# A change to a kernel

A Trainium2 kernel in raw Bass. Each change is traced through the code before it is run; then its result is given, and at the end why.

## The inputs

From the reference program:

~~~python
kernel_name = 'mk_xattn_ffn_d2_seqx_r4_020f58'
~~~

The reference program's inputs, by name, type and shape:

~~~text
x: float32 [4, 512, 512]
ctx_512: float32 [4, 512, 128]
L0_xattn_W_k: float32 [128, 128]
L0_xattn_b_k: float32 [128]
L0_xattn_ln_gamma: float32 [512]
L0_xattn_ln_beta: float32 [512]
L0_ffn_rn_pre1: float32 [512]
L0_ffn_rn_pre2: float32 [512]
L0_ffn_rn_post1: float32 [512]
L0_ffn_rn_post2: float32 [512]
L0_ffn_rn_post: float32 [512]
L0_ffn_w_gate: float32 [512, 2048]
L0_ffn_w_up: float32 [512, 2048]
L0_ffn_w_down: float32 [2048, 512]
L0_ffn_router_w: float32 [512, 8]
L0_ffn_router_scale: float32 [512]
L0_ffn_per_expert_scale: float32 [8]
L0_ffn_we_gate: float32 [8, 512, 256]
L0_ffn_we_up: float32 [8, 512, 256]
L0_ffn_we_down: float32 [8, 256, 512]
L1_xattn_q_norm_w: float32 [512]
L1_xattn_k_norm_w: float32 [128]
L1_xattn_w_out: float32 [512, 512]
L1_ffn_w_gate: float32 [2048, 512]
L1_ffn_w_up: float32 [2048, 512]
L1_ffn_w_down: float32 [512, 2048]
~~~

## The kernel

This version passes the check below. Parts that the changes do not touch are left out, as marked.

~~~python
from contextlib import ExitStack
import concourse.bass as bass
from concourse import mybir
ALU = mybir.AluOpType
ACT = mybir.ActivationFunctionType
AX = mybir.AxisListType
F32 = mybir.dt.float32
F32R = mybir.dt.float32r
BF16 = mybir.dt.bfloat16
P = 128
CREDIT = 2
LEAD = 4
def two_layers(nc, x_in, ctx_in, ctxT_in, wkT_in, bk_in, gamma_in, beta_in, ffn_w_in, rn_pre_in, rn_post_in,
              router_in, router_scale_in, expert_scale_in, q_w_in, k_w_in, woT_in, cos_in, sin_in, out):
    B, S, D = x_in.shape
    C = ctx_in.shape[2]
    NT = B * S // P
    TB = S // P
    KD = D // P
# ... lines 20 to 23 left out
    E = router_in.shape[1]
    HT = ffn_w_in.shape[0] // 3
    STEPS = HT * B
    SIM_SCALE = float(D) ** -0.5
# ... lines 28 to 30 left out
    with ctx:
        def sem(name):
            return ctx.enter_context(nc.semaphore(name))
        def sb(name, shape, dt=F32, scope=None):
            return (scope or ctx).enter_context(nc.sbuf_tensor(name, shape, dt))
        ps = ctx.enter_context(nc.psum_tensor("ps", [P, 8, 512], F32))
        x = sb("x", [P, NT, D])
        ident = sb("ident", [P, P])
        identb = sb("identb", [P, P], BF16)
        maskb = sb("maskb", [P, P], BF16)
        bst = sb("bst", [P, NT, 6])
        mv = sb("mv", [P, NT, 2])
        vv = sb("vv", [P, NT])
        sd = sb("sd", [P, NT])
        r0 = sb("r0", [P, NT])
        r1 = sb("r1", [P, NT])
        rs = sb("rs", [P, NT])
        nmr = sb("nmr", [P, NT])
        xt_scope = ExitStack()
        xTh = sb("xTh", [P, KD, NT * P], F32R, xt_scope)
        xTl = sb("xTl", [P, KD, NT * P], F32R, xt_scope)
        xn = sb("xn", [P, 2, D], F32, xt_scope)
        a_scope = ExitStack()
        gammaB = sb("gammaB", [P, D], F32, a_scope)
        betaB = sb("betaB", [P, D], F32, a_scope)
        bk = sb("bk", [P, 1], F32, a_scope)
        wk32 = sb("wk32", [P, C], F32, a_scope)
        wkh = sb("wkh", [P, C], F32R, a_scope)
        wkl = sb("wkl", [P, C], F32R, a_scope)
        cT32 = sb("cT32", [P, S], F32, a_scope)
        cTh = sb("cTh", [P, S], F32R, a_scope)
        cTl = sb("cTl", [P, S], F32R, a_scope)
        kvf = sb("kvf", [P, S], F32, a_scope)
        kvTh = sb("kvTh", [P, B, S], F32R, a_scope)
        kvTl = sb("kvTl", [P, B, S], F32R, a_scope)
        kvh = sb("kvh", [P, NT, C], F32R, a_scope)
# ... lines 67 to 73 stand in the diff
        mxa = sb("mxa", [P, NT], F32, a_scope)
        nma = sb("nma", [P, NT], F32, a_scope)
        sma = sb("sma", [P, NT], F32, a_scope)
        rca = sb("rca", [P, NT], F32, a_scope)
        a_scope.close()
# ... lines 79 to 85 stand in the diff
        wl = sb("wl", [P, 2, 3, D], F32R, f_scope)
        act_o = sb("act_o", [P, 2, S], F32, f_scope)
        hid = sb("hid", [P, 2, S], F32, f_scope)
# ... lines 89 to 94 stand in the diff
        rws = sb("rws", [P, KD, E], F32, f_scope)
        rwh = sb("rwh", [P, KD, E], F32R, f_scope)
        rwl = sb("rwl", [P, KD, E], F32R, f_scope)
        pesB = sb("pesB", [P, E], F32, f_scope)
        desc = sb("desc", [P, E], F32, f_scope)
        lg, lg2, key, oh1, oh2 = (sb("r_" + n, [P, NT, E], F32, f_scope) for n in ("lg", "lg2", "key", "oh1", "oh2"))
# ... lines 101 to 155 left out
        aff_dram = nc.dram_tensor("aff_dram", (E, NT * P), F32, kind="Internal").ap()
        def sems(*names):
            return [sem(n) for n in names]
        phase_done, consts_ready = sems("phase_done", "consts_ready")
        x_loaded = sems(*(f"x_loaded{b}" for b in range(B)))
        stored = sems(*(f"stored{b}" for b in range(B)))
        small_loaded, ctxT_loaded = sems("small_loaded", "ctxT_loaded")
        dve_chain, act_chain, pool_chain = sems("dve_chain", "act_chain", "pool_chain")
        root_asked, root_done = sems("root_asked", "root_done")
# ... lines 165 to 172 stand in the diff
            "aff_ready", "aff_turned", "aff_copied", "aff_stored", "acc_zero", "aff_asked", "aff_exp")
        w_loaded = sems("w_loaded0", "w_loaded1")
        aff_loaded = sems(*(f"aff_loaded{b}" for b in range(B)))
        w_high, w_low, gate_done, up_done, out_done = sems("w_high", "w_low", "gate_done", "up_done", "out_done")
        act_ready, aff_applied, hid_ready, hid_high, hid_low, acc_added = sems(
            "act_ready", "aff_applied", "hid_ready", "hid_high", "hid_low", "acc_added")
        squares_ready, g_parts, g_sum, g_added = sems("squares_ready", "g_parts", "g_sum", "g_added")
        xr_loaded = sems(*(f"xr_loaded{i}" for i in range(4)))
        b_loaded, k_ready, k_turned, k_high, k_low, k_spun, wo_high, wo_low = sems(
            "b_loaded", "k_ready", "k_turned", "k_high", "k_low", "k_spun", "wo_high", "wo_low")
        u_ready, qa_ready, qb_ready, qs_ready, q_turned, q_high, q_low = sems(
            "u_ready", "qa_ready", "qb_ready", "qs_ready", "q_turned", "q_high", "q_low")
        k_stored, kt_loaded, rows_scaled = sems("k_stored", "kt_loaded", "rows_scaled")
        q_high_stored = sems("q_high_stored0", "q_high_stored1")
        q_low_stored = sems("q_low_stored0", "q_low_stored1")
        qt_loaded = sems(*(f"qt_loaded{t}" for t in range(TB)))
        s_done, min_ready, exp_done, rinv_ready, p_turned, p_copied_act, p_copied_dve, pv_done, o_done, rt_copied, attn_ready = sems(
            "s_done", "min_ready", "exp_done", "rinv_ready", "p_turned", "p_copied_act", "p_copied_dve", "pv_done", "o_done",
            "rt_copied", "attn_ready")
        attn_high, attn_low, proj_done, proj_added, vb_ready = sems("attn_high", "attn_low", "proj_done", "proj_added", "vb_ready")
        block = ctx.enter_context(nc.Block())
        ENGINES = 5
        LN_EPS, RMS0_EPS, RMS1_EPS = 1e-5, 1e-6, 1e-5
# ... lines 196 to 227 left out
        ACT_PER_SEQ, DVE_PER_SEQ = (sum(k[0] < NU for k in keys) for keys in (ACT_KEYS, DVE_KEYS))
        def bank_of(steps, i):
            before = 0 if steps is FIRST else LAG
            return 4 + (before + sum(s_[0] in ("turn", "project") for s_ in steps[:i])) % 2
        def count(b, per_seq, k):
# ... lines 233 to 238 stand in the diff
        def step_no(part, i, j):
            return i * (2 * B) + (part * STEPS + j)
        def next_tile(part, i, j, chain_end):
            k = j // B + 1
            if j % B == 0:
                return None
            if isinstance(i, int) and 2 * i + k >= HT:
                if chain_end:
                    return None
                return part + 1, i * 2 + (part * HT + k), k % 2
            return part, i * 2 + (part * HT + k), k % 2
# ... lines 250 to 265 stand in the diff
            load(rw32[:, :, :], router_in.rearrange("(k p) e -> p k e", p=P)).then_inc(small_loaded, 16)
            load(rsc[:, :], router_scale_in).then_inc(small_loaded, 16)
            load(pesB[:, :], expert_scale_in.broadcast_to((P, E))).then_inc(small_loaded, 16)
            for q in range(2):
                load(raw[:, q, :, :], ffn_w_in[q]).then_inc(w_loaded[q], 16)
            sp.wait_ge(aff_copied, 1)
            load(aff_dram, lgT).then_inc(aff_stored, 16)
            def stream(part, i):
                for q in range(2):
                    sp.wait_ge(w_low, i * 6 + 3 * (part * HT + q + 1))
                    load(raw[:, q, :, :], ffn_w_in[bass.ds(i * 2 + (part * HT + q + 2), 1)].rearrange("o p m n -> p (o m) n")).then_inc(w_loaded[q], 16)
# ... lines 277 to 279 left out
            for b in range(B):
                load(affB[:, b, :], aff_dram[0:1, b * S:(b + 1) * S].broadcast_to((P, S))).then_inc(aff_loaded[b], 16)
            for q in range(2):
                sp.wait_ge(w_low, 3 * (HT - 2 + q) + 3)
                load(raw[:, q, :, :], ffn_w_in[HT + q]).then_inc(w_loaded[q], 16)
            with sp.Fori(0, HT // 2 - 1) as i:
                stream(1, i)
                for b in range(B):
                    sp.wait_ge(aff_applied, step_no(0, i, B + b + 1))
                    load(affB[:, b, :], aff_dram[bass.ds(i + 1, 1), b * S:(b + 1) * S].broadcast_to((P, S))).then_inc(aff_loaded[b], 16)
            end_phase(sp, 2)
            for k in range(3):
                load(postB[:, k, :], rn_post_in[k:k + 1, :].broadcast_to((P, D))).then_inc(small_loaded, 16)
            for t in range(NT):
                if t >= 4:
                    sp.wait_ge(g_added, t - 3)
                load(xr[:, t % 4, :], x_dram[:, t, :]).then_inc(xr_loaded[t % 4], 16)
            end_phase(sp, 3)
            load(V[:, :, :], ctx_in.rearrange("b (t p) c -> p (b t) c", p=P)).then_inc(b_loaded, 16)
            load(cosB[:, :, :], cos_in.rearrange("(t p) c -> p t c", p=P)).then_inc(b_loaded, 16)
            load(sinB[:, :, :], sin_in.rearrange("(t p) c -> p t c", p=P)).then_inc(b_loaded, 16)
            for k in range(2):
                load(qwB[:, k, :], q_w_in[k:k + 1, :].broadcast_to((P, D))).then_inc(b_loaded, 16)
                load(kwB[:, k, :], k_w_in[k:k + 1, :].broadcast_to((P, C))).then_inc(b_loaded, 16)
            load(wo32[:, :, :], woT_in.rearrange("(k p) n -> p k n", p=P)).then_inc(b_loaded, 16)
            for b in range(B):
                sp.wait_ge(k_high, b + 1)
                load(k_dram[0, b].bitcast(F32), th[:, b % 2, :].bitcast(F32)).then_inc(k_stored, 16)
                sp.wait_ge(k_low, b + 1)
                load(k_dram[1, b].bitcast(F32), tl[:, b % 2, :].bitcast(F32)).then_inc(k_stored, 16)
                sp.wait_ge(k_stored, 32 * (b + 1))
                sp.sem_inc(k_spun, 1)
            for t in range(NT):
                sp.wait_ge(q_high, t + 1)
                load(q_dram[0, t].bitcast(F32), th[:, t % 2, :].bitcast(F32)).then_inc(q_high_stored[t % 2], 16)
                sp.wait_ge(q_low, t + 1)
                load(q_dram[1, t].bitcast(F32), tl[:, t % 2, :].bitcast(F32)).then_inc(q_low_stored[t % 2], 16)
# ... lines 317 to 321 left out
            for q in range(2):
                load(raw[:, q, :, :], ffn_w_in[2 * HT + q]).then_inc(w_loaded[q], 16)
            with sp.Fori(0, HT // 2 - 1) as i:
                stream(2, i)
            for b in range(B):
                sp.wait_ge(acc_added, 3 * STEPS - B + b + 1 + CREDIT)
                load(out[b].rearrange("(t p) d -> p t d", p=P), x[:, TB * b:TB * b + TB, :]).then_inc(stored[b], 16)
# ... lines 329 to 331 left out
        def _(pool):
            chained = [0]
            def link(ins):
                chained[0] += 1
                ins.then_inc(pool_chain, 1)
                pool.wait_ge(pool_chain, chained[0])
            link(nc.gpsimd.memset(ident[:, :], 1.0))
            link(nc.gpsimd.affine_select(out=ident[:, :], in_=ident[:, :], compare_op=ALU.is_equal, fill=0.0, base=0,
                                         pattern=[[-1, P]], channel_multiplier=1))
            link(nc.gpsimd.tensor_copy(identb[:, :], ident[:, :]))
# ... lines 342 to 347 stand in the diff
            pool.wait_ge(x_spilled, 16)
            pool.wait_ge(xn_ready, 2 * NT)
            nc.gpsimd.memset(accM[:, :, :], 0.0).then_inc(acc_zero, 1)
            pool.wait_ge(aff_stored, 16)
            nc.gpsimd.memset(accD[:, :, :], 0.0).then_inc(acc_zero, 1)
            end_phase(pool, 2)
            for t in range(NT):
                pool.wait_ge(g_parts, t + 1)
                nc.gpsimd.tensor_tensor(out=tc_[:, t, :], in0=ta[:, t % 2, :], in1=tb[:, t % 2, :], op=ALU.add).then_inc(g_sum, 1)
            end_phase(pool, 3)
# ... lines 358 to 367 left out
            for t in range(NT):
# ... lines 369 to 375 left out
                nc.gpsimd.tensor_tensor(out=qv[:, :, H2:HD], in0=uv[:, :, 0:H2], in1=sv[:, :, H2:HD], op=ALU.mult).then_inc(qb_ready, 1)
# ... lines 377 to 387 left out
        def _(pe):
            mm, turn = nc.tensor.matmul, nc.tensor.transpose
            def three(out_ap, ah, al, bh, bl, start, stop):
                mm(out_ap, ah, bh, start=start, stop=False)
                mm(out_ap, ah, bl, start=False, stop=False)
                return mm(out_ap, al, bh, start=False, stop=stop)
            def prep(k):
                for t in range(NT):
                    pe.wait_ge(xn_ready, NT * k + t + 1)
                    if t >= 2:
                        pe.wait_ge(xt_low, NT * k + t - 1)
                    for d in range(KD):
                        last = turn(ps[:, t % 2, d * P:(d + 1) * P], xn[:, t % 2, d * P:(d + 1) * P], ident[:, :])
                    last.then_inc(xt_turned, 1)
# ... lines 402 to 431 left out
                for j in range(2 * B):
                    if j < 2 * B - 1 or not chain_end:
                        gate_up(part, HT // 2 - 1, j + 1)
                    down(part, HT // 2 - 1, j)
            pe.wait_ge(consts_ready, 1)
# ... lines 437 to 468 stand in the diff
                bs = slice(b * S, (b + 1) * S)
                for d in range(KD):
                    last = three(ps[0:E, 4 + b, :], rwh[:, d, :], rwl[:, d, :], xTh[:, d, bs], xTl[:, d, bs], d == 0, d == KD - 1)
            last.then_inc(lg_done, 1)
            pe.wait_ge(lg_copied, 1)
            for t in range(NT):
                last = turn(ps[:, 2, t * E:(t + 1) * E], lgT[:, t // TB, t % TB * P:(t % TB + 1) * P], ident[0:E, 0:E])
# ... lines 476 to 523 left out
            def wait_copied(b, n, kt):
                if kt % 2:
                    pe.wait_ge(p_copied_dve, count(b, DVE_PER_SEQ, DVE_KEYS.index((n, kt)) + 1))
                else:
                    pe.wait_ge(p_copied_act, count(b, ACT_PER_SEQ, ACT_KEYS.index((n, kt)) + 1))
# ... lines 529 to 534 left out
            def values(b, n, kt):
# ... lines 536 to 545 left out
                if end_of_unit(n, kt):
                    pe.wait_ge(rinv_ready, count(b, NU, n + 1))
                    turn(ps[:, 6 + n % 2, P:2 * P], rE[:, n % 4, :, :].rearrange("p h c -> p (h c)"), ident[:, :]).then_inc(o_done, 1)
# ... lines 549 to 574 left out
            pe.wait_ge(xt_low, 3 * NT)
            ffn(2, True, True)
        @block.scalar
        def _(act):
            func = nc.scalar.activation
            chained, roots = [0], [0]
            def link(ins):
                chained[0] += 1
                ins.then_inc(act_chain, 1)
                act.wait_ge(act_chain, chained[0])
            def root():
                roots[0] += 1
                act.wait_ge(root_asked, roots[0])
                func(sd[:, :], vv[:, :], ACT.Sqrt).then_inc(root_done, 1)
            def prep(k):
                root()
                for t in range(NT):
                    act.wait_ge(xt_turned, NT * k + t + 1)
                    func(xTh[:, :, t * P:(t + 1) * P], ps[:, t % 2, :].rearrange("p (k n) -> p k n", k=KD), ACT.Copy).then_inc(xt_high, 1)
# ... lines 594 to 603 left out
            def step(part, i, j, chain_end):
# ... lines 605 to 616 left out
                func(hidh[:, q, :], hid[:, q, :], ACT.Copy).then_inc(hid_high, 1)
# ... lines 618 to 626 left out
                    step(part, HT // 2 - 1, j, chain_end)
            def first_split(m):
                if m < 2:
                    for d in range(KD):
                        dsl = slice(d * P, (d + 1) * P)
                        last = func(wh[:, 0, m, dsl], raw[:, 0, m, dsl], ACT.Copy, scale=rnp[:, 0, d:d + 1])
# ... lines 633 to 641 stand in the diff
                func(cTh[:, :], cT32[:, :], ACT.Copy).then_inc(ctx_high, 1)
                act.wait_ge(kv_done, b + 1)
# ... lines 644 to 676 stand in the diff
            func(lgT, ps[0:E, 4:8, :], ACT.Copy).then_inc(lg_copied, 1)
            act.wait_ge(aff_asked, 1)
# ... lines 679 to 685 stand in the diff
            for k, a in ((0, accD), (1, accM)):
                for t in range(NT):
                    link(func(sq[:, :], a[:, t, :], ACT.Square, accum_out=ssq[:, k, t:t + 1]))
            act.sem_inc(squares_ready, 1)
            root()
            root()
# ... lines 692 to 702 left out
            func(woh[:, :, :], wo32[:, :, :], ACT.Copy).then_inc(wo_high, 1)
            for b in range(B):
# ... lines 705 to 707 left out
                func(th[:, b % 2, :], ps[:, b % 2, :], ACT.Copy).then_inc(k_high, 1)
# ... lines 709 to 712 left out
            def query_high(t):
# ... lines 714 to 716 left out
                func(th[:, t % 2, :], ps[:, t % 2, :], ACT.Copy).then_inc(q_high, 1)
            for t in range(NT):
                if t >= TB:
                    act.wait_ge(qs_ready, t - TB + 1)
                func(u[:, t % TB, :], x[:, t, :], ACT.Identity, bias=nmr[:, t:t + 1], scale=rs[:, t:t + 1]).then_inc(u_ready, 1)
# ... lines 722 to 728 left out
            def exponential(b, n, hp):
                act.wait_ge(min_ready, count(b, 2 * NU, 2 * n + hp + 1))
                if hp == 0:
                    act.wait_ge(p_turned, count(b, PER_SEQ, KEYS.index((n - 1, 0)) if n else 0))
                    act.wait_ge(rinv_ready, count(b, NU, n - 3))
                for h in (2 * hp, 2 * hp + 1):
                    last = func(Pr[:, n % 2, h, 0:(unit(n)[0] + 1) * P], ps[:, h, 0:(unit(n)[0] + 1) * P], ACT.Exp,
                                bias=mnb[:, n % 2, h:h + 1], scale=-1.0, accum_out=smb[:, n % 4, h:h + 1])
                last.then_inc(exp_done, 1)
            def copy_p(b, n, kt, bank):
                act.wait_ge(p_turned, count(b, PER_SEQ, KEYS.index((n, kt)) + 1))
                act.wait_ge(pv_done, count(b, PER_SEQ, KEYS.index((n, kt)) - 3))
                func(PT[:, KEYS.index((n, kt)) % 4, :], ps[:, bank, :], ACT.Copy).then_inc(p_copied_act, 1)
            def copy_inverses(b, n):
                act.wait_ge(o_done, count(b, NU, n + 1))
                act.wait_ge(attn_ready, count(b, NU, n - 1))
                func(rT[:, n % 2, :], ps[:, 6 + n % 2, P:2 * P], ACT.Copy).then_inc(rt_copied, 1)
            def attend(b, steps):
                due, finished = [], []
                for i, (kind, n, k) in enumerate(steps):
# ... lines 749 to 763 left out
                    elif kind == "split":
# ... lines 765 to 768 left out
                        func(aTh[:, n % 2, :, :], aT[:, n % 2, :, :], ACT.Copy).then_inc(attn_high, 1)
# ... lines 770 to 775 left out
            end_phase(act, 5)
            prep(2)
            ffn(2, True, True)
        @block.vector
        def _(dve):
            V_ = nc.vector
            chained, roots = [0], [0]
            def link(ins):
# ... lines 784 to 798 stand in the diff
                link(last)
                link(V_.tensor_scalar(vv[:, :], mv[:, :, 1], mul, add, ALU.mult, ALU.add))
                rsqrt(rs[:, :])
                if factor is not None:
                    link(V_.tensor_scalar(rs[:, :], rs[:, :], factor, None, ALU.mult))
                link(V_.scalar_tensor_tensor(out=nmr[:, :], in0=mv[:, :, 0], scalar=-1.0, in1=rs[:, :], op0=ALU.mult, op1=ALU.mult))
            def x_stats(arrivals=None):
                for t in range(NT):
                    if arrivals and t % TB == 0:
                        dve.wait_ge(arrivals[t // TB], 16)
                    last = V_.bn_stats(bst[:, t, :], x[:, t, :])
                link(last)
            def prep(k):
                def low(t):
                    dve.wait_ge(xt_high, NT * k + t + 1)
                    V_.tensor_tensor(out=xTl[:, :, t * P:(t + 1) * P], in0=ps[:, t % 2, :].rearrange("p (k n) -> p k n", k=KD),
                                     in1=xTh[:, :, t * P:(t + 1) * P].bitcast(F32), op=ALU.subtract).then_inc(xt_low, 1)
                for t in range(NT):
                    if t >= 2:
                        dve.wait_ge(xt_turned, NT * k + t - 1)
                    V_.tensor_scalar(xn[:, t % 2, :], x[:, t, :], mv[:, t, 0:1], rs[:, t:t + 1], ALU.subtract, ALU.mult).then_inc(xn_ready, 1)
                    if t >= 1:
                        low(t - 1)
                low(NT - 1)
# ... lines 823 to 832 left out
            def hidden(part, i, j, nxt):
                s, q, b = step_no(part, i, j), j % 2, j % B
                dve.wait_ge(act_ready, s + 1)
                if part == 1:
                    if j // B % 2 == 0:
                        dve.wait_ge(aff_loaded[b], i * 16 + 16 * (j // (2 * B) + 1))
                    V_.tensor_tensor(out=act_o[:, q, :], in0=act_o[:, q, :], in1=affB[:, b, :], op=ALU.mult).then_inc(aff_applied, 1)
# ... lines 840 to 842 left out
                V_.tensor_tensor(out=hid[:, q, :], in0=act_o[:, q, :], in1=ps[:, 2 + q, :], op=ALU.mult).then_inc(hid_ready, 1)
# ... lines 844 to 846 left out
                V_.tensor_tensor(out=hidl[:, q, :], in0=hid[:, q, :], in1=hidh[:, q, :].bitcast(F32), op=ALU.subtract).then_inc(hid_low, 1)
            def add(part, i, j):
# ... lines 849 to 852 left out
                V_.tensor_tensor(out=acc, in0=acc, in1=ps[:, 4:8, :], op=ALU.add).then_inc(acc_added, 1)
            def ffn(part, chain_start, chain_end):
# ... lines 855 to 858 left out
                with dve.Fori(0, HT // 2 - 1) as i:
                    for j in range(2 * B):
                        hidden(part, i, j + 1, next_tile(part, i, j + 1, chain_end))
                        add(part, i, j)
                i = HT // 2 - 1
                for j in range(2 * B):
                    if j < 2 * B - 1:
                        hidden(part, i, j + 1, next_tile(part, i, j + 1, chain_end))
                    elif not chain_end:
                        hidden(part + 1, 0, 0, None)
                    add(part, i, j)
            for s_, k in ((hid_low, CREDIT), (acc_added, CREDIT), (hid_ready, CREDIT),
                          *((s_, LEAD) for s_ in (min_ready, rinv_ready, p_copied_dve, attn_ready, attn_low, proj_added))):
# ... lines 872 to 919 stand in the diff
            last.then_inc(rw_scaled, 1)
            dve.wait_ge(rw_high, 1)
            V_.tensor_tensor(out=rwl[:, :, :], in0=rws[:, :, :], in1=rwh[:, :, :].bitcast(F32), op=ALU.subtract).then_inc(rw_low, 1)
            dve.wait_ge(lg_turned, 1)
            dve.wait_ge(consts_ready, 2)
            def over_e(a):
                return a.unsqueeze(2).broadcast_to((P, NT, E))
            descB = desc[:, :].unsqueeze(1).broadcast_to((P, NT, E))
            link(V_.tensor_copy(lg[:, :, :], ps[:, 2, 0:NT * E].rearrange("p (t e) -> p t e", e=E)))
# ... lines 929 to 937 left out
            V_.tensor_tensor(out=lg2[:, :, :], in0=lg[:, :, :], in1=over_e(m1[:, :]), op=ALU.subtract).then_inc(aff_asked, 1)
            link(V_.tensor_tensor(out=oh1[:, :, :], in0=oh1[:, :, :], in1=oh2[:, :, :], op=ALU.add))
            dve.wait_ge(aff_exp, 1)
            link(V_.tensor_tensor(out=key[:, :, :], in0=key[:, :, :], in1=oh1[:, :, :], op=ALU.mult))
            link(V_.tensor_reduce(m1[:, :], key[:, :, :], AX.X, ALU.add))
            link(V_.reciprocal(m2[:, :], m1[:, :]))
            link(V_.tensor_tensor(out=key[:, :, :], in0=key[:, :, :], in1=over_e(m2[:, :]), op=ALU.mult))
            V_.tensor_tensor(out=lg[:, :, :], in0=key[:, :, :], in1=pesB[:, :].unsqueeze(1).broadcast_to((P, NT, E)), op=ALU.mult).then_inc(aff_ready, 1)
            dve.wait_ge(acc_zero, 2)
# ... lines 947 to 953 stand in the diff
                rsqrt(rr[:, k, :])
            for t in range(NT):
                if t >= 2:
                    dve.wait_ge(g_sum, t - 1)
                V_.scalar_tensor_tensor(out=ta[:, t % 2, :], in0=accD[:, t, :], scalar=rr[:, 0, t:t + 1], in1=postB[:, 0, :], op0=ALU.mult, op1=ALU.mult)
                V_.scalar_tensor_tensor(out=tb[:, t % 2, :], in0=accM[:, t, :], scalar=rr[:, 1, t:t + 1], in1=postB[:, 1, :],
                                        op0=ALU.mult, op1=ALU.mult).then_inc(g_parts, 1)
            dve.wait_ge(squares_ready, 2)
            link(V_.tensor_scalar(vv[:, :], ssq[:, 2, :], 1.0 / D, RMS0_EPS, ALU.mult, ALU.add))
            rsqrt(rr[:, 2, :])
            for t in range(NT):
                link(V_.scalar_tensor_tensor(out=ta[:, t % 2, :], in0=tc_[:, t, :], scalar=rr[:, 2, t:t + 1], in1=postB[:, 2, :], op0=ALU.mult, op1=ALU.mult))
                dve.wait_ge(xr_loaded[t % 4], 16 * (t // 4 + 1))
                V_.tensor_tensor(out=x[:, t, :], in0=ta[:, t % 2, :], in1=xr[:, t % 4, :], op=ALU.add).then_inc(g_added, 1)
# ... lines 968 to 982 left out
            for b in range(B):
                bt = slice(b * TB, (b + 1) * TB)
# ... lines 985 to 996 left out
            V_.tensor_tensor(out=wol[:, :, :], in0=wo32[:, :, :], in1=woh[:, :, :].bitcast(F32), op=ALU.subtract).then_inc(wo_low, 1)
            for b in range(B):
# ... lines 999 to 1001 left out
                V_.tensor_tensor(out=tl[:, b % 2, :], in0=ps[:, b % 2, :], in1=th[:, b % 2, :].bitcast(F32), op=ALU.subtract).then_inc(k_low, 1)
# ... lines 1003 to 1005 left out
            def query_low(t):
# ... lines 1007 to 1009 left out
                V_.tensor_tensor(out=tl[:, t % 2, :], in0=ps[:, t % 2, :], in1=th[:, t % 2, :].bitcast(F32), op=ALU.subtract).then_inc(q_low, 1)
            dve.wait_ge(k_spun, B)
            for t in range(NT):
# ... lines 1013 to 1015 left out
                V_.tensor_tensor(out=qa[:, t % 2, :], in0=u[:, t % TB, :], in1=wcos[:, t % TB, :], op=ALU.mult).then_inc(qa_ready, 1)
# ... lines 1017 to 1020 left out
                V_.tensor_tensor(out=qa[:, t % 2, :], in0=qa[:, t % 2, :], in1=qb[:, t % 2, :], op=ALU.add).then_inc(qs_ready, 1)
# ... lines 1022 to 1027 left out
            def inverse(b, n):
                dve.wait_ge(exp_done, count(b, 2 * NU, 2 * n + 2))
                dve.wait_ge(o_done, count(b, NU, n - 3))
                V_.reciprocal(rE[:, n % 4, :, :], smb[:, n % 4, :].unsqueeze(2).broadcast_to((P, HG, HD))).then_inc(rinv_ready, 1)
            def normed(b, n):
# ... lines 1033 to 1036 left out
                V_.tensor_tensor(out=aT[:, qt % 2, g, :], in0=ps[:, 6 + n % 2, 0:P], in1=rT[:, n % 2, :], op=ALU.mult).then_inc(attn_ready, 1)
            def copy_p(b, n, kt, bank):
                dve.wait_ge(p_turned, count(b, PER_SEQ, KEYS.index((n, kt)) + 1))
                dve.wait_ge(pv_done, count(b, PER_SEQ, KEYS.index((n, kt)) - 3))
# ... lines 1041 to 1128 left out
~~~

## The check

Each version is built for the chip and then run in the instruction-level simulator with its race detector on. The run must end, and the outputs must be finite and agree with the reference within bounds. A version can fail by a data race, a semaphore race, a deadlock, NaN or inf, wrong values, a read of memory that it has not written, or a refusal by the build. The simulator fills memory that was never written with NaN and refuses most reads of bytes that still belong to an earlier tile. The race detector takes semaphore waits and drains, with what follows from them, as order. Queue order serves between TensorE's matmuls and transposes, except in the row-tile case below; on another engine it does not order a compute instruction's write after an earlier compute instruction's read, whatever the distance. It also counts as data races, when nothing orders them, two engines on one PSUM bank and 32-partition quadrant, reads included; two matmuls from different row tiles of one tiling mode into one bank and quadrant; and two Pool instructions in which different Q7 cores both read or both write the same 16 partitions, the cores being counted from each operand's start partition. A wait on an engine's compute instruction covers its earlier compute instructions. Most reads of SBUF or PSUM bytes last written under another tensor's name are refused, padding included.

## Change 1, to the kernel above

~~~diff
--- before.py
+++ after.py
@@ -67,7 +67,6 @@
         kvl = sb("kvl", [P, NT, C], F32R, a_scope)
         oTh = sb("oTh", [P, S], F32R, a_scope)
         oTl = sb("oTl", [P, S], F32R, a_scope)
-        sim = sb("sim", [P, NT, D], F32, a_scope)
         va = sb("va", [P, 2, D], F32, a_scope)
         vb = sb("vb", [P, 2, D], F32, a_scope)
         vc = sb("vc", [P, 2, D], F32, a_scope)
@@ -79,7 +78,6 @@
         acc_scope = ExitStack()
         accD = sb("accD", [P, NT, D], F32, acc_scope)
         accM = x
-        lgT = accD[0:E, 0:B, :]
         f_scope = ExitStack()
         raw = sb("raw", [P, 2, 3, D], F32, f_scope)
         wh = sb("wh", [P, 2, 3, D], F32R, f_scope)
@@ -89,6 +87,7 @@
         hidh = sb("hidh", [P, 2, S], F32R, f_scope)
         hidl = sb("hidl", [P, 2, S], F32R, f_scope)
         affB = sb("affB", [P, B, S], F32, f_scope)
+        lgT = affB[0:E, :, :]
         rnp = sb("rnp", [P, 2, KD], F32, f_scope)
         rw32 = sb("rw32", [P, KD, E], F32, f_scope)
         rsc = sb("rsc", [P, KD], F32, f_scope)
@@ -165,8 +164,10 @@
         xn_ready, xt_turned, xt_high, xt_low = sems("xn_ready", "xt_turned", "xt_high", "xt_low")
         wk_high, ctx_high, ctx_low, kv_done, kv_biased, kvT_high, kvT_low, kv_turned, kv_high, kv_low = sems(
             "wk_high", "ctx_high", "ctx_low", "kv_done", "kv_biased", "kvT_high", "kvT_low", "kv_turned", "kv_high", "kv_low")
-        pkv_done, pkv_high, pkv_low, sim_done, sim_copied = sems("pkv_done", "pkv_high", "pkv_low", "sim_done", "sim_copied")
+        pkv_done, pkv_high, pkv_low, sim_done = sems("pkv_done", "pkv_high", "pkv_low", "sim_done")
         a_weighed, a_scaled, a_max, a_exp, a_added = sems("a_weighed", "a_scaled", "a_max", "a_exp", "a_added")
+        wk_loaded = sem("wk_loaded")
+        rows_ready = sem("rows_ready")
         x_spilled, rw_scaled, rw_high, rw_low, lg_done, lg_copied, lg_turned = sems(
             "x_spilled", "rw_scaled", "rw_high", "rw_low", "lg_done", "lg_copied", "lg_turned")
         aff_ready, aff_turned, aff_copied, aff_stored, acc_zero, aff_asked, aff_exp = sems(
@@ -233,6 +234,9 @@
             return b * per_seq + (k + LEAD)
         def end_of_unit(n, kt):
             return kt == unit(n)[0]
+        NORMS = [(0, 0), (0, 1), (1, 0), (0, 2), (1, 1), (0, 3), (1, 2), (1, 3)]
+        def row_no(k, b, i):
+            return NORMS.index((k, b)) * TB + i
         def end_phase(eng, n):
             eng.drain().then_inc(phase_done, 1)
             eng.wait_ge(phase_done, ENGINES * n)
@@ -250,16 +254,16 @@
         @block.sync
         def _(sp):
             load = nc.sync.dma_start
-            for b in range(B):
-                load(x[:, TB * b:TB * b + TB, :], x_in[b].rearrange("(t p) d -> p t d", p=P)).then_inc(x_loaded[b], 16)
-            load(wk32[:, :], wkT_in).then_inc(small_loaded, 16)
-            load(bk[:, :], bk_in.rearrange("(p o) -> p o", o=1)).then_inc(small_loaded, 16)
-            load(gammaB[:, :], gamma_in.broadcast_to((P, D))).then_inc(small_loaded, 16)
-            load(betaB[:, :], beta_in.broadcast_to((P, D))).then_inc(small_loaded, 16)
+            load(wk32[:, :], wkT_in).then_inc(wk_loaded, 16)
+            load(bk[:, :], bk_in.rearrange("(p o) -> p o", o=1)).then_inc(wk_loaded, 16)
             for b in range(B):
                 if b:
                     sp.wait_ge(ctx_low, b)
                 load(cT32[:, :], ctxT_in[:, b * S:(b + 1) * S]).then_inc(ctxT_loaded, 16)
+                load(x[:, TB * b:TB * b + TB, :], x_in[b].rearrange("(t p) d -> p t d", p=P)).then_inc(x_loaded[b], 16)
+                if b == 0:
+                    load(gammaB[:, :], gamma_in.broadcast_to((P, D))).then_inc(small_loaded, 16)
+                    load(betaB[:, :], beta_in.broadcast_to((P, D))).then_inc(small_loaded, 16)
             end_phase(sp, 1)
             load(x_dram, x[:, :, :]).then_inc(x_spilled, 16)
             load(rnp[:, :, :], rn_pre_in).then_inc(small_loaded, 16)
@@ -342,6 +346,12 @@
             link(nc.gpsimd.memset(maskb[:, :], 0.0))
             nc.gpsimd.affine_select(out=maskb[:, :], in_=maskb[:, :], compare_op=ALU.is_ge, fill=1e30, base=0,
                                     pattern=[[-1, P]], channel_multiplier=1).then_inc(consts_ready, 1)
+            pool.wait_ge(small_loaded, 32)
+            for t in range(NT):
+                pool.wait_ge(a_scaled, t + 1)
+                if t >= 2:
+                    pool.wait_ge(a_exp, t - 1)
+                nc.gpsimd.tensor_tensor(out=vb[:, t % 2, :], in0=va[:, t % 2, :], in1=gammaB[:, :], op=ALU.mult).then_inc(a_weighed, 1)
             end_phase(pool, 1)
             nc.gpsimd.iota(desc[:, :], pattern=[[-1, E]], base=E, channel_multiplier=0,
                            allow_small_or_imprecise_dtypes=True).then_inc(consts_ready, 1)
@@ -437,32 +447,48 @@
             pe.sem_inc(out_done, CREDIT)
             for s_ in (s_done, p_turned, pv_done, o_done, proj_done):
                 pe.sem_inc(s_, LEAD)
-            for b in range(B):
+            def project_context(b):
                 pe.wait_ge(ctx_low, b + 1)
-                three(ps[:, 4, :], wkh[:, :], wkl[:, :], cTh[:, :], cTl[:, :], True, True).then_inc(kv_done, 1)
+                three(ps[:, 2, :], wkh[:, :], wkl[:, :], cTh[:, :], cTl[:, :], True, True).then_inc(kv_done, 1)
                 pe.wait_ge(kv_biased, b + 1)
                 if b:
                     pe.wait_ge(kv_low, b)
                 for j in range(TB):
-                    last = turn(ps[:, 5, j * P:(j + 1) * P], kvf[:, j * P:(j + 1) * P], ident[:, :])
+                    last = turn(ps[:, 3, j * P:(j + 1) * P], kvf[:, j * P:(j + 1) * P], ident[:, :])
                 last.then_inc(kv_turned, 1)
-            prep(0)
-            for b in range(B):
+            def turn_rows(k, b):
+                for i in range(TB):
+                    m = row_no(k, b, i)
+                    pe.wait_ge(xn_ready, m + 1)
+                    if m >= 2:
+                        pe.wait_ge(xt_low, m - 1)
+                    for d in range(KD):
+                        last = turn(ps[:, m % 2, d * P:(d + 1) * P], xn[:, m % 2, d * P:(d + 1) * P], ident[:, :])
+                    last.then_inc(xt_turned, 1)
+            def similarities(b):
                 bs = slice(b * S, (b + 1) * S)
-                pe.wait_ge(xt_low, TB * (b + 1))
+                pe.wait_ge(xt_low, row_no(0, b, TB - 1) + 1)
                 pe.wait_ge(kv_low, b + 1)
                 for j in range(KD):
                     last = three(ps[:, 2, :], kvh[:, TB * b + j, :], kvl[:, TB * b + j, :], xTh[:, j, bs], xTl[:, j, bs], j == 0, j == KD - 1)
                 last.then_inc(pkv_done, 1)
                 pe.wait_ge(pkv_low, b + 1)
                 for i in range(TB):
-                    n = TB * b + i
-                    if n >= 2:
-                        pe.wait_ge(sim_copied, n - 1)
+                    if b:
+                        pe.wait_ge(a_scaled, TB * (b - 1) + i + 1)
                     isl = slice(i * P, (i + 1) * P)
-                    three(ps[:, 6 + n % 2, :], oTh[:, isl], oTl[:, isl], kvTh[:, b, :], kvTl[:, b, :], True, True).then_inc(sim_done, 1)
-            end_phase(pe, 1)
-            prep(1)
+                    three(ps[:, 4 + i, :], oTh[:, isl], oTl[:, isl], kvTh[:, b, :], kvTl[:, b, :], True, True).then_inc(sim_done, 1)
+            project_context(0)
+            turn_rows(0, 0)
+            similarities(0)
+            for b in range(B):
+                if b + 1 < B:
+                    project_context(b + 1)
+                    turn_rows(0, b + 1)
+                    similarities(b + 1)
+                if b == B - 1:
+                    end_phase(pe, 1)
+                turn_rows(1, b)
             pe.wait_ge(rw_low, 1)
             pe.wait_ge(xt_low, 2 * NT)
             for b in range(B):
@@ -633,9 +659,16 @@
                 else:
                     last = func(wh[:, 0, m, :], raw[:, 0, m, :], ACT.Copy)
                 last.then_inc(w_high, 1)
-            act.wait_ge(small_loaded, 64)
-            func(wkh[:, :], wk32[:, :], ACT.Copy).then_inc(wk_high, 1)
-            for b in range(B):
+            def root_of(b):
+                bt = slice(TB * b, TB * b + TB)
+                roots[0] += 1
+                act.wait_ge(root_asked, roots[0])
+                func(sd[:, bt], vv[:, bt], ACT.Sqrt).then_inc(root_done, 1)
+            asked = [0]
+            def rows_scales():
+                asked[0] += 1
+                act.wait_ge(rows_ready, asked[0])
+            def project_context(b):
                 act.wait_ge(ctxT_loaded, 16 * (b + 1))
                 if b:
                     act.wait_ge(kv_done, b)
@@ -644,33 +677,77 @@
                 if b:
                     act.wait_ge(kv_turned, b)
                     act.wait_ge(kvT_low, b)
-                func(kvf[:, :], ps[:, 4, :], ACT.Identity, bias=bk[:, 0:1]).then_inc(kv_biased, 1)
+                func(kvf[:, :], ps[:, 2, :], ACT.Identity, bias=bk[:, 0:1]).then_inc(kv_biased, 1)
                 act.wait_ge(kv_biased, b + 1)
                 func(kvTh[:, b, :], kvf[:, :], ACT.Copy).then_inc(kvT_high, 1)
                 act.wait_ge(kv_turned, b + 1)
-                func(kvh[:, TB * b:TB * (b + 1), :], ps[:, 5, :].rearrange("p (j c) -> p j c", c=C), ACT.Copy).then_inc(kv_high, 1)
-            prep(0)
-            for b in range(B):
+                func(kvh[:, TB * b:TB * (b + 1), :], ps[:, 3, :].rearrange("p (j c) -> p j c", c=C), ACT.Copy).then_inc(kv_high, 1)
+            def normed_row(k, b, i):
+                m, t = row_no(k, b, i), TB * b + i
+                if m >= 2:
+                    act.wait_ge(xt_turned, m - 1)
+                func(xn[:, m % 2, :], x[:, t, :], ACT.Identity, bias=nmr[:, t:t + 1], scale=rs[:, t:t + 1]).then_inc(xn_ready, 1)
+            def row_high(k, b, i):
+                m, t = row_no(k, b, i), TB * b + i
+                act.wait_ge(xt_turned, m + 1)
+                if k:
+                    act.wait_ge(pkv_done, b + 1)
+                func(xTh[:, :, t * P:(t + 1) * P], ps[:, m % 2, :].rearrange("p (k n) -> p k n", k=KD), ACT.Copy).then_inc(xt_high, 1)
+            def normed_rows(k, b):
+                for i in range(TB):
+                    normed_row(k, b, i)
+                    if i:
+                        row_high(k, b, i - 1)
+                row_high(k, b, TB - 1)
+            def products_high(b):
                 act.wait_ge(pkv_done, b + 1)
                 if b:
                     act.wait_ge(sim_done, TB * b)
                 func(oTh[:, :], ps[:, 2, :], ACT.Copy).then_inc(pkv_high, 1)
-                for i in range(TB):
-                    n = TB * b + i
-                    act.wait_ge(sim_done, n + 1)
-                    func(sim[:, n, :], ps[:, 6 + n % 2, :], ACT.Copy).then_inc(sim_copied, 1)
-            root()
-            for t in range(NT):
-                act.wait_ge(a_weighed, t + 1)
+            def scaled(t):
+                act.wait_ge(sim_done, t + 1)
                 if t >= 2:
-                    act.wait_ge(a_exp, t - 1)
-                func(vb[:, t % 2, :], va[:, t % 2, :], ACT.Copy, scale=rs[:, t:t + 1]).then_inc(a_scaled, 1)
+                    act.wait_ge(a_weighed, t - 1)
+                func(va[:, t % 2, :], ps[:, 4 + t % TB, :], ACT.Identity, bias=nmr[:, t:t + 1], scale=rs[:, t:t + 1]).then_inc(a_scaled, 1)
+            def exponential(t):
                 act.wait_ge(a_max, t + 1)
                 if t >= 2:
                     act.wait_ge(a_added, t - 1)
                 func(vc[:, t % 2, :], vb[:, t % 2, :], ACT.Exp, bias=nma[:, t:t + 1], accum_out=sma[:, t:t + 1]).then_inc(a_exp, 1)
-            end_phase(act, 1)
-            prep(1)
+            act.wait_ge(wk_loaded, 32)
+            func(wkh[:, :], wk32[:, :], ACT.Copy).then_inc(wk_high, 1)
+            root_of(0)
+            project_context(0)
+            rows_scales()
+            normed_rows(0, 0)
+            products_high(0)
+            for b in range(B):
+                t = TB * b
+                root_of(b)
+                if b + 1 < B:
+                    root_of(b + 1)
+                rows_scales()
+                scaled(t)
+                scaled(t + 1)
+                if b + 1 < B:
+                    project_context(b + 1)
+                    rows_scales()
+                    normed_row(0, b + 1, 0)
+                for i in range(TB):
+                    exponential(t + i)
+                    if i + 2 < TB:
+                        scaled(t + i + 2)
+                    if b + 1 < B:
+                        row_high(0, b + 1, i)
+                        if i + 1 < TB:
+                            normed_row(0, b + 1, i + 1)
+                if b + 1 < B:
+                    products_high(b + 1)
+                if b == B - 1:
+                    end_phase(act, 1)
+                root_of(b)
+                rows_scales()
+                normed_rows(1, b)
             act.wait_ge(rw_scaled, 1)
             func(rwh[:, :, :], rws[:, :, :], ACT.Copy).then_inc(rw_high, 1)
             act.wait_ge(lg_done, 1)
@@ -679,7 +756,7 @@
             func(key[:, :, :], lg2[:, :, :], ACT.Exp).then_inc(aff_exp, 1)
             act.wait_ge(aff_turned, 1)
             func(lgT, ps[0:E, 4:8, :], ACT.Copy).then_inc(aff_copied, 1)
-            act.wait_ge(small_loaded, 128)
+            act.wait_ge(small_loaded, 96)
             ffn(0, True, False)
             ffn(1, False, True)
             end_phase(act, 2)
@@ -784,15 +861,28 @@
                 chained[0] += 1
                 ins.then_inc(dve_chain, 1)
                 dve.wait_ge(dve_chain, chained[0])
-            def rsqrt(dst):
+            def ask_root():
                 roots[0] += 1
                 dve.sem_inc(root_asked, 1)
-                dve.wait_ge(root_done, roots[0])
-                link(V_.reciprocal(r0[:, :], sd[:, :]))
-                link(V_.tensor_tensor(out=r1[:, :], in0=r0[:, :], in1=r0[:, :], op=ALU.mult))
-                link(V_.tensor_tensor(out=r1[:, :], in0=r1[:, :], in1=vv[:, :], op=ALU.mult))
-                link(V_.tensor_scalar(r1[:, :], r1[:, :], -0.5, 1.5, ALU.mult, ALU.add))
-                link(V_.tensor_tensor(out=dst, in0=r0[:, :], in1=r1[:, :], op=ALU.mult))
+                return roots[0]
+            def rsqrt(dst, asked=None, ts=slice(0, NT)):
+                dve.wait_ge(root_done, asked or ask_root())
+                link(V_.reciprocal(r0[:, ts], sd[:, ts]))
+                link(V_.tensor_tensor(out=r1[:, ts], in0=r0[:, ts], in1=r0[:, ts], op=ALU.mult))
+                link(V_.tensor_tensor(out=r1[:, ts], in0=r1[:, ts], in1=vv[:, ts], op=ALU.mult))
+                link(V_.tensor_scalar(r1[:, ts], r1[:, ts], -0.5, 1.5, ALU.mult, ALU.add))
+                link(V_.tensor_tensor(out=dst, in0=r0[:, ts], in1=r1[:, ts], op=ALU.mult))
+            def ask_deviations(ts, mul, add):
+                for t in range(ts.start, ts.stop):
+                    last = V_.bn_aggr(mv[:, t, :], bst[:, t, :])
+                link(last)
+                link(V_.tensor_scalar(vv[:, ts], mv[:, ts, 1], mul, add, ALU.mult, ALU.add))
+                return ask_root()
+            def take_deviations(ts, asked, factor=None):
+                rsqrt(rs[:, ts], asked, ts)
+                if factor is not None:
+                    link(V_.tensor_scalar(rs[:, ts], rs[:, ts], factor, None, ALU.mult))
+                V_.scalar_tensor_tensor(out=nmr[:, ts], in0=mv[:, ts, 0], scalar=-1.0, in1=rs[:, ts], op0=ALU.mult, op1=ALU.mult).then_inc(rows_ready, 1)
             def deviations(mul, add, factor=None):
                 for t in range(NT):
                     last = V_.bn_aggr(mv[:, t, :], bst[:, t, :])
@@ -872,48 +962,81 @@
                 dve.sem_inc(s_, k)
             dve.wait_ge(wk_high, 1)
             V_.tensor_tensor(out=wkl[:, :], in0=wk32[:, :], in1=wkh[:, :].bitcast(F32), op=ALU.subtract)
-            for b in range(B):
+            def project_context(b):
                 dve.wait_ge(ctx_high, b + 1)
                 V_.tensor_tensor(out=cTl[:, :], in0=cT32[:, :], in1=cTh[:, :].bitcast(F32), op=ALU.subtract).then_inc(ctx_low, 1)
                 dve.wait_ge(kvT_high, b + 1)
                 V_.tensor_tensor(out=kvTl[:, b, :], in0=kvf[:, :], in1=kvTh[:, b, :].bitcast(F32), op=ALU.subtract).then_inc(kvT_low, 1)
                 dve.wait_ge(kv_high, b + 1)
-                V_.tensor_tensor(out=kvl[:, TB * b:TB * (b + 1), :], in0=ps[:, 5, :].rearrange("p (j c) -> p j c", c=C),
+                V_.tensor_tensor(out=kvl[:, TB * b:TB * (b + 1), :], in0=ps[:, 3, :].rearrange("p (j c) -> p j c", c=C),
                                  in1=kvh[:, TB * b:TB * (b + 1), :].bitcast(F32), op=ALU.subtract).then_inc(kv_low, 1)
-            x_stats(x_loaded)
-            deviations(1.0, LN_EPS)
-            prep(0)
-            for b in range(B):
+            def tiles_of(b):
+                return slice(TB * b, TB * b + TB)
+            def row_stats(b):
+                for t in range(TB * b, TB * b + TB):
+                    last = V_.bn_stats(bst[:, t, :], x[:, t, :])
+                link(last)
+            def row_low(k, b, i):
+                m, t = row_no(k, b, i), TB * b + i
+                dve.wait_ge(xt_high, m + 1)
+                V_.tensor_tensor(out=xTl[:, :, t * P:(t + 1) * P], in0=ps[:, m % 2, :].rearrange("p (k n) -> p k n", k=KD),
+                                 in1=xTh[:, :, t * P:(t + 1) * P].bitcast(F32), op=ALU.subtract).then_inc(xt_low, 1)
+            def products_low(b):
                 dve.wait_ge(pkv_high, b + 1)
                 V_.tensor_tensor(out=oTl[:, :], in0=ps[:, 2, :], in1=oTh[:, :].bitcast(F32), op=ALU.subtract).then_inc(pkv_low, 1)
-                for i in range(TB):
-                    n = TB * b + i
-                    dve.wait_ge(sim_copied, n + 1)
-                    last = V_.bn_stats(bst[:, n, :], sim[:, n, :])
-            link(last)
-            deviations(SIM_SCALE * SIM_SCALE, 1e-6, SIM_SCALE)
-            def a_residual(t):
+            def weighed(t):
+                dve.wait_ge(a_weighed, t + 1)
+                link(V_.tensor_tensor_reduce(vb[:, t % 2, :], vb[:, t % 2, :], betaB[:, :], 1.0, -3.0e38, ALU.add, ALU.max, mxa[:, t:t + 1]))
+                V_.tensor_scalar(nma[:, t:t + 1], mxa[:, t:t + 1], -1.0, None, ALU.mult).then_inc(a_max, 1)
+            def residual(t):
                 dve.wait_ge(a_exp, t + 1)
                 link(V_.reciprocal(rca[:, t:t + 1], sma[:, t:t + 1]))
                 V_.scalar_tensor_tensor(out=x[:, t, :], in0=vc[:, t % 2, :], scalar=rca[:, t:t + 1], in1=x[:, t, :],
                                         op0=ALU.mult, op1=ALU.add).then_inc(a_added, 1)
-            for t in range(NT):
-                if t >= 2:
-                    dve.wait_ge(a_scaled, t - 1)
-                V_.scalar_tensor_tensor(out=va[:, t % 2, :], in0=sim[:, t, :], scalar=mv[:, t, 0:1], in1=gammaB[:, :],
-                                        op0=ALU.subtract, op1=ALU.mult).then_inc(a_weighed, 1)
-                if t >= 1:
-                    a_residual(t - 1)
-                dve.wait_ge(a_scaled, t + 1)
-                link(V_.tensor_tensor_reduce(vb[:, t % 2, :], vb[:, t % 2, :], betaB[:, :], 1.0, -3.0e38, ALU.add, ALU.max, mxa[:, t:t + 1]))
-                V_.tensor_scalar(nma[:, t:t + 1], mxa[:, t:t + 1], -1.0, None, ALU.mult).then_inc(a_max, 1)
-            a_residual(NT - 1)
-            dve.wait_ge(a_added, NT)
-            end_phase(dve, 1)
-            x_stats()
-            deviations(1.0 + RMS0_EPS, RMS0_EPS * LN_EPS)
-            prep(1)
-            dve.wait_ge(small_loaded, 128)
+            dve.wait_ge(x_loaded[0], 16)
+            row_stats(0)
+            asked = ask_deviations(tiles_of(0), 1.0, LN_EPS)
+            project_context(0)
+            take_deviations(tiles_of(0), asked)
+            for i in range(TB):
+                row_low(0, 0, i)
+            products_low(0)
+            for b in range(B):
+                t = TB * b
+                for i in range(TB):
+                    dve.wait_ge(sim_done, t + i + 1)
+                    last = V_.bn_stats(bst[:, t + i, :], ps[:, 4 + i, :])
+                link(last)
+                asked = ask_deviations(tiles_of(b), SIM_SCALE * SIM_SCALE, 1e-6)
+                if b + 1 < B:
+                    dve.wait_ge(x_loaded[b + 1], 16)
+                    row_stats(b + 1)
+                    asked_after = ask_deviations(tiles_of(b + 1), 1.0, LN_EPS)
+                take_deviations(tiles_of(b), asked, SIM_SCALE)
+                if b + 1 < B:
+                    take_deviations(tiles_of(b + 1), asked_after)
+                    project_context(b + 1)
+                if b:
+                    for i in range(TB):
+                        row_low(1, b - 1, i)
+                for i in range(TB):
+                    weighed(t + i)
+                    if i:
+                        residual(t + i - 1)
+                    if b + 1 < B:
+                        row_low(0, b + 1, i)
+                residual(t + TB - 1)
+                dve.wait_ge(a_added, t + TB)
+                if b + 1 < B:
+                    products_low(b + 1)
+                if b == B - 1:
+                    end_phase(dve, 1)
+                row_stats(b)
+                asked = ask_deviations(tiles_of(b), 1.0 + RMS0_EPS, RMS0_EPS * LN_EPS)
+                take_deviations(tiles_of(b), asked)
+            for i in range(TB):
+                row_low(1, B - 1, i)
+            dve.wait_ge(small_loaded, 96)
             link(V_.tensor_scalar(rsc[:, :], rsc[:, :], float(D) ** -0.5, None, ALU.mult))
             for d in range(KD):
                 last = V_.tensor_scalar(rws[:, d, :], rw32[:, d, :], rsc[:, d:d + 1], None, ALU.mult)
@@ -947,7 +1070,7 @@
             ffn(0, True, False)
             ffn(1, False, True)
             end_phase(dve, 2)
-            dve.wait_ge(small_loaded, 176)
+            dve.wait_ge(small_loaded, 144)
             dve.wait_ge(squares_ready, 1)
             for k in range(2):
                 link(V_.tensor_scalar(vv[:, :], ssq[:, k, :], 1.0 / D, RMS0_EPS, ALU.mult, ALU.add))
~~~

### Trace

**Step 1. The hunks in order.**
- `sim` is deleted. `lgT` moves from `accD` to `affB[0:E, :, :]`.
- Semaphores: `sim_copied` goes; `wk_loaded` and `rows_ready` arrive.
- `NORMS` and `row_no` number 8 groups of `TB` rows across both norms.
- SP: `wk32` and `bk` load first on `wk_loaded`; `x` loads are interleaved with `cT32`; `gammaB` and `betaB` stay on `small_loaded`.
- Pool: multiplies `va` by `gammaB` into `vb` and increments `a_weighed`.
- PE: `project_context` (banks 2, 3), `turn_rows` (banks 0, 1), `similarities` (banks 2, 4 to 7), pipelined over `b`.
- ACT: `root_of`, `rows_scales`, `normed_row`, `row_high`, `scaled`, `exponential`, in a new order.
- Constants: the `small_loaded` waits become 96 and 144.
- DVE: `rsqrt` is split into ask and take, with slices; the loop over `b` is new; `row_low(1, b - 1)` runs one iteration late.

**Step 2. Sizes.** `lgT` holds [E, B, S] copied from `ps[0:E, 4:8, :]`, which is 4 × 512, and `ps[:, 2, :]` receives the S columns of `cTh`. So S = 512, B = 4, TB = 4, NT = 16. `NORMS` with `b` from 0 to 3 agrees. D = 512 and KD = 4.

**Step 3. Load counts.** `small_loaded` gets 2 loads in phase 1 (32), then `rnp`, `rw32`, `rsc` and `pesB` (96), then three `postB` loads (144). Each constant matches. DVE reads `betaB` after `a_weighed`, and Pool counts that only after `pool.wait_ge(small_loaded, 32)`, so the data has landed. `wk_loaded` at 32 is the full sum of its two DMAs.

**Step 4. `lgT` in `affB`.** Is it overwritten before it is stored? The SP load `load(aff_dram, lgT)` increments `aff_stored`. Whether SP waits on that before filling `affB` falls in lines 277 to 279, which are left out. The old code had to order the read of `aff_dram` after this same store, but the line is unseen. The name read is the one written, `affB`.

**Step 5. PSUM banks.** Bank 2: the projection is read by ACT for `kvf`, and PE passes `pe.wait_ge(kv_biased, b + 1)` before the product goes there. ACT then DVE read the product, and `pe.wait_ge(pkv_low, b + 1)` precedes the next projection. Bank 3 turns over through `kv_low`. In banks 4 to 7, could DVE's `bn_stats` collide with ACT's `scaled`? ACT passes `rows_scales()` first, and DVE's `rows_ready` increment follows the linked statistics. PE rewrites bank 4 + i only after `a_scaled` reaches `TB * (b - 1) + i + 1`. No conflict there.

**Step 6. Root and scale counts.** DVE asks x0 (1), sim0 (2), x1 (3), norm0 (4), sim1 (5), x2 (6). ACT serves `root_of(0)`, then `root_of(0)`, `root_of(1)`, `root_of(0)`, then `root_of(1)`, `root_of(2)`: the same order and slices. `rows_ready` runs x0, sim0, x1, norm0 as 1, 2, 3, 4, which is how ACT waits. The numbering agrees; whether the requests are always answered depends on where each engine stands.

**Step 7. First trip, b = 0.** PE finishes rows 0 to 3 and sims 1 to 4. DVE asks 2 and 3, and ACT answers both. ACT scales tiles 0 and 1 and projects context 1, then `normed_row(0, 1, 0)` is row 4. At i = 0 DVE's `weighed(0)` gets `a_weighed` 1 from Pool, ACT exponentiates, and `row_high` gives `xt_high` 5. At i = 3 ACT needs `a_max` 4: DVE gives it after `row_low(0, 1, 2)`, whose `xt_high` 7 came at ACT's i = 2. `row_low(0, 1, 3)` takes `xt_low` to 8. `products_high(1)` and `products_low(1)` pass, and PE issues sims 5 to 8, since `a_scaled` is already 4. All three reach norm 1 of `b` = 0.

**Step 8. Norm 1 of `b` = 0, rows 8 to 11.** `row_no(1, 0, i)` is 8 + i. DVE runs `row_stats(0)`, ask 4 and take, which ACT answers through `root_of(b)`. DVE then leaves iteration 0 without any `row_low(1, 0, i)`. ACT enters `normed_rows(1, 0)`: normed 8, normed 9 (`xt_turned` 8), high 8, normed 10 (`xt_turned` 9), high 9, normed 11 (`xt_turned` 10), then high 10, which waits for `xt_turned` 11.

PE turns rows 8 and 9 with `xt_low` at 7 and 8, both held. For row 10, `pe.wait_ge(xt_low, m - 1)` asks for 9. Who supplies the ninth count?

**Step 9. The ninth `xt_low`.** It is DVE's `row_low(1, 0, 0)`, placed in iteration b = 1 under `if b:`. Before it DVE executes, in order:
- `sim_done` 5 to 8, available;
- ask 5, then `x_loaded[2]`, whose load follows `ctx_low` 2, available;
- ask 6;
- `take_deviations(tiles_of(b), asked, SIM_SCALE)`, whose `rsqrt` begins `dve.wait_ge(root_done, asked or ask_root())` with `asked` = 5.

`root_done` 5 comes from ACT's `root_of(1)` at the head of its iteration b = 1. ACT reaches that only after `normed_rows(1, 0)` ends, and it stands at `act.wait_ge(xt_turned, m + 1)` with m = 10.

The cycle: ACT waits for PE's turn of row 10, PE waits for DVE's `xt_low` 9, DVE waits for ACT's `root_done` 5.

**Step 10. Could a credit break it?** The printed DVE credit list names `hid_low`, `acc_added`, `hid_ready` and the `LEAD` group; neither `xt_low` nor `root_done` is in it. PE's printed credits do not include `xt_turned`. The buffers are two deep (`m % 2`) and four rows must pass, so timing cannot help: the slot of row 8 stays held until its low half is taken.

**Step 11. Remaining places, up to that point.** `va` is reused after `a_weighed` t - 1, `vb` after `a_exp` t - 1, `vc` after `a_added` t - 1. `oTh` is rewritten after `sim_done` 4. `xTh` of `b` = 0 is rewritten after `pkv_done` 1. `rs` and `nmr` of `b` = 0 are rewritten for the sims after `sim_done`, which follows ACT's reads, and for norm 1 after `a_added`. `mv` is rewritten after a linked statistic, whose wait covers the unlinked `nmr` op. Pool's `tensor_tensor` has SBUF operands only, all over the same partitions. No race shows before the stall.

**Step 12. Weighing.** Removing `sim` frees space, and no illegal operand appears. The three-way wait at row 10 is certain on every schedule and precedes phase 2, so it should be met first. The forecast is a hang.

Verdict before the run: it deadlocks (chance of passing: 3 in 100).

### Result

The version deadlocked.

~~~text
DeadlockException: Deadlock detected!
simulate(): machine quiescent with 25 timeline(s) still parked — deadlock:
  core 0 I-394: parked on SemWait { wait: SyncWait { sync_type: semaphore, id: 136, ant_name: Some("a_scaled"), wait_mode: sem_ge_imm, wait_value: Some(5), wait_reg: None }, receive_overhead_ns: 8 }
  core 0 I-5034: parked on SemWait { wait: SyncWait { sync_type: semaphore, id: 118, ant_name: Some("xt_turned"), wait_mode: sem_ge_imm, wait_value: Some(11), wait_reg: None }, receive_overhead_ns: 4 }
  core 0 I-65: parked on SemWait { wait: SyncWait { sync_type: semaphore, id: 123, ant_name: Some("ctx_low"), wait_mode: sem_ge_imm, wait_value: Some(3), wait_reg: None }, receive_overhead_ns: 0 }
  core 0 I-7041: parked on SemWait { wait: SyncWait { sync_type: semaphore, id: 116, ant_name: Some("root_done"), wait_mode: sem_ge_imm, wait_value: Some(5), wait_reg: None }, receive_overhead_ns: 7 }
[cut]
~~~

## Trying a fix

Step 9 found this fault. ACT is parked on `xt_turned` 11 and DVE on `root_done` 5; PE's `xt_low` 9 falls in the cut part. The repair must supply low halves 9 to 12 before DVE waits for ACT's root, in every iteration.

~~~diff
--- before.py
+++ after.py
@@ -1013,11 +1013,11 @@
                     row_stats(b + 1)
                     asked_after = ask_deviations(tiles_of(b + 1), 1.0, LN_EPS)
+                if b:
+                    for i in range(TB):
+                        row_low(1, b - 1, i)
                 take_deviations(tiles_of(b), asked, SIM_SCALE)
                 if b + 1 < B:
                     take_deviations(tiles_of(b + 1), asked_after)
                     project_context(b + 1)
-                if b:
-                    for i in range(TB):
-                        row_low(1, b - 1, i)
                 for i in range(TB):
                     weighed(t + i)
~~~

DVE now takes each low half before its next `root_done` wait, so PE can turn all four rows and ACT can reach `root_of(b)`. The order of rows still follows `NORMS`, and requests still run to 12 in phase 1 on both engines. No count or byte of space changes. The walk through the last iteration closes. What remains is a hidden race in later trips or the `lgT` move, whose SP wait is unseen; success is likely. Chance of passing: 87 in 100.

The patched version passed the check.

The pass bears out the cycle and cure; the patched version was not run on a chip. Three statements need correcting. "must supply low halves 9 to 12": 9 and 10 already let PE turn rows 10 and 11 and ACT leave the group, so 11 and 12 need not come before the `root_done` wait. "in every iteration": b = 0 has none, by `if b:`. "12 in phase 1": the twelfth follows `end_phase`. DVE gives up doing `take_deviations` and `project_context` ahead of these rows.

## Why change 1 failed

The deciding rule comes from the code: a wait blocks everything behind it on its engine, and `xn` and banks 0 and 1 hold two rows for a group of four. Before the change `prep(1)` took each low half inside its own row loop, the last one right after it, with no root request between them. A chip would hang too; the Trainium skill's "Debugging Trainium Hangs" lists an unsatisfiable set of semaphore waits as a cause.

The trace in hindsight. Steps 8 and 9 decided it, and their numbers hold when recounted. Step 10 rightly found no printed credit for these semaphores.

Step 4 rested on left-out lines for the order between the `aff_dram` store and the refill of `affB`. The deadlock comes earlier and does not settle that; the patched version's pass settles it for the checker only, as it does the race closures of steps 5 and 11. The trace named no second fault, and the run showed none.

To carry over. When a change defers one engine's share of a multi-row group behind other waits, as into its next loop iteration, compare the group's length with the buffer depth. Where the group is longer, check that no wait placed before the work that frees a slot needs an engine still held inside that group.
